# A change to a kernel

A Trainium2 kernel in raw Bass. Each change is traced through the code before it is run; then its result is given, and at the end why.

## The inputs

The reference program's inputs, by name, type and shape:

~~~text
x: float32 [4, 1024, 512]
ctx_1024: float32 [4, 1024, 512]
L0_xattn_Wq: float32 [512, 512]
L0_xattn_bq: float32 [512]
L0_xattn_Wk: float32 [512, 512]
L0_xattn_bk: float32 [512]
L0_xattn_Wv: float32 [512, 512]
L0_xattn_bv: float32 [512]
L0_xattn_Wo: float32 [512, 512]
L0_xattn_bo: float32 [512]
L0_xattn_gamma: float32 [512]
L0_xattn_beta: float32 [512]
L1_xattn_gamma: float32 [512]
L1_xattn_beta: float32 [512]
~~~

## The kernel

This version passes the check below.

~~~python
from contextlib import ExitStack
import concourse.bass as bass
from concourse import mybir
F32 = mybir.dt.float32
F32R = mybir.dt.float32r
ALU = mybir.AluOpType
ACT = mybir.ActivationFunctionType
AX = mybir.AxisListType
class Stream:
    def __init__(self, engine, sem):
        self.engine, self.sem, self.count, self.seen = engine, sem, 0, {}
    def wait(self, *marks):
        for sem, value in marks:
            if self.seen.get(id(sem), 0) < value:
                self.seen[id(sem)] = value
                self.engine.wait_ge(sem, value)
    def do(self, instruction):
        instruction(self.engine)
    def mark(self, instruction):
        self.count += 1
        instruction(self.engine).then_inc(self.sem, 1)
        return self.sem, self.count
class Landing:
    def __init__(self, sem):
        self.sem, self.count = sem, 0
    def dma(self, stream, start):
        self.count += 16
        stream.do(lambda e: start(e).then_inc(self.sem, 16))
    def mark(self):
        return self.sem, self.count
def build(nc, x, xT, ctx, ctxT, WqT, bq, WkT, bk, WvT, bv, WoT, bo, gamma0, beta0, gamma1, beta1, out):
    B, S, D = x.shape
    P = nc.NUM_PARTITIONS
    DK = 32
    QUAD = P // DK
    G = D // P
    CH = 256
    NC = S // CH
    TPC = CH // P
    KT = S // P
    STEPS = KT
    HALF = 512
    SCALE = float(DK) ** -0.5
    LN_EPS, ATTN_EPS = 1e-5, 1e-6
    LEAD = 3
    LAG = 5
    NQ, NP, NSTAGE = 3, 7, 2
    SPLIT = 3 * DK
    ROWS = SPLIT + 2 * QUAD
    UNITS = NC * G
    with ExitStack() as c:
        def sb(name, shape, dt=F32):
            return c.enter_context(nc.sbuf_tensor(name, shape, dt))
        def ps(name, cols):
            return c.enter_context(nc.psum_tensor(name, [P, cols], F32))
        def sem(name):
            return c.enter_context(nc.semaphore(name))
        wq = sb("wq", [P, G, D])
        wo = sb("wo", [P, G, D])
        k_stack = sb("k_stack", [P, G * QUAD, S], F32R)
        q_stack = sb("q_stack", [P, NQ, QUAD, CH], F32R)
        v_sb = sb("v_sb", [P, KT, D])
        xT_sb = sb("xT_sb", [P, 2, G, CH])
        stage_h = sb("stage_h", [P, NSTAGE, CH], F32R)
        stage_l = sb("stage_l", [P, NSTAGE, CH], F32R)
        outT = sb("outT", [P, 2, G, CH])
        kv_sb = sb("kv_sb", [P, G, D])
        ksum_sb = sb("ksum_sb", [P, D])
        x_nat = sb("x_nat", [P, 2, D])
        y_sb = sb("y_sb", [P, D])
        x1_sb = sb("x1_sb", [P, D])
        e_sb = sb("e_sb", [P, 2, D])
        phi_sb = sb("phi_sb", [P, D])
        phiT_sb = sb("phiT_sb", [P, D])
        rows_sb = {n: sb(n + "_row", [P, D]) for n in ("bv", "bo", "gamma0", "beta0", "gamma1", "beta1")}
        bq_col = sb("bq_col", [P, G])
        bk_col = sb("bk_col", [P, G])
        ident = sb("ident", [P, P])
        ones = sb("ones", [P, P])
        onehot = sb("onehot", [P, QUAD])
        maxes = sb("maxes", [P, 2, 2, TPC, QUAD])
        max_row = sb("max_row", [P, TPC, QUAD])
        neg_max = sb("neg_max", [P, 2, TPC, 2 * QUAD], F32R)
        stats = sb("stats", [P, 6])
        mean_var = sb("mean_var", [P, 2])
        var_eps = sb("var_eps", [P, 1])
        neg_mean = sb("neg_mean", [P, 1])
        rstd = sb("rstd", [P, 1])
        shift = sb("shift", [P, 1])
        minus_half = sb("minus_half", [P, 1])
        z_sb = sb("z_sb", [P, 3])
        den_inverse = sb("den_inverse", [P, CH // DK])
        with ExitStack() as early:
            def sb_early(name, shape, dt=F32):
                return early.enter_context(nc.sbuf_tensor(name, shape, dt))
            wk = sb_early("wk", [P, G, D])
            wv = sb_early("wv", [P, G, D])
            ctxT_sb = sb_early("ctxT_sb", [P, G, S])
            k_high = sb_early("k_high", [P, HALF], F32R)
            k_low = sb_early("k_low", [P, HALF], F32R)
        p_ring = sb("p_ring", [P, NP, QUAD * CH])
        pair_sum = sb("pair_sum", [P, 2, QUAD * CH])
        quad_sum = sb("quad_sum", [P, QUAD * CH])
        scoreT = [ps(f"scoreT{i}", HALF) for i in range(3)]
        score = [ps(f"score{i}", HALF) for i in range(3)]
        acc = ps("acc", HALF)
        misc = ps("misc", HALF)
        pe, act, dve, pool, sp = (Stream(engine, sem(name)) for engine, name in (
            (nc.tensor, "pe"), (nc.scalar, "act"), (nc.vector, "dve"), (nc.gpsimd, "pool"), (nc.sync, "sp")))
        land = {n: Landing(sem("dma_" + n)) for n in
                ("wq", "wo", "wk0", "wk1", "wk2", "wk3", "wv", "rows", "cols", "xT0", "xT1", "ctxT0", "ctxT1",
                 "x_nat0", "x_nat1", "out0", "out1")}
        free = {}
        def released(name):
            return free.get(name, [])
        cleared = pool.mark(lambda e: e.memset(ident[:], 0.0))
        hot_cleared = pool.mark(lambda e: e.memset(onehot[:], 0.0))
        pool.wait(cleared)
        ident_ready = pool.mark(lambda e: e.affine_select(
            out=ident[:], in_=ident[:], compare_op=ALU.not_equal, fill=1.0, base=0,
            pattern=[[-1, P]], channel_multiplier=1))
        hot = hot_cleared
        for r in range(2):
            pool.wait(hot)
            hot = pool.mark(lambda e, r=r: e.affine_select(
                out=onehot[:], in_=onehot[:], compare_op=ALU.not_equal, fill=1.0,
                base=-(SPLIT + r * QUAD), pattern=[[-1, QUAD]], channel_multiplier=1))
        ones_ready = pool.mark(lambda e: e.memset(ones[:], 1.0))
        half_ready = pool.mark(lambda e: e.memset(minus_half[:], -0.5))
        dve.wait(hot)
        for g in range(G):
            hot_ready = dve.mark(lambda e, g=g: e.tensor_copy(
                k_stack[SPLIT:ROWS, g * QUAD:(g + 1) * QUAD, :],
                onehot[SPLIT:ROWS, :].unsqueeze(2).to_broadcast([2 * QUAD, QUAD, S])))
        for dst, src in ((bq_col, bq), (bk_col, bk)):
            land["cols"].dma(sp, lambda e, d=dst, s=src: e.dma_start(
                d[:], s.rearrange("(t p) -> p t", p=P), allow_slow_non_contiguous=True))
        land_cols = land["cols"].mark()
        land_rows = (land["rows"].sem, 6 * 16)
        def load_rest():
            for name, src in (("bv", bv), ("bo", bo), ("gamma0", gamma0), ("beta0", beta0),
                              ("gamma1", gamma1), ("beta1", beta1)):
                land["rows"].dma(sp, lambda e, n=name, s=src: e.dma_start(
                    rows_sb[n][:], s.partition_broadcast(P)))
            land["wq"].dma(sp, lambda e: e.dma_start(wq[:], WqT.rearrange("(t p) n -> p t n", p=P)))
            land["wo"].dma(sp, lambda e: e.dma_start(wo[:], WoT.rearrange("(t p) n -> p t n", p=P)))
            load_xT(0)
            load_xT(1)
        n_stage = [0]
        stage_land = [Landing(sem(f"dma_stage{i}")) for i in range(NSTAGE + 1)]
        def project_split(weight, bias, src, g, bank, bank_name, high_out, low_out, landed):
            pe.wait(*released(bank_name))
            for t in range(G - 1):
                pe.do(lambda e: e.matmul(bank, weight[:, t, g * P:(g + 1) * P], src[:, t, :],
                                         start=t == 0, stop=False))
                if t % 2:
                    yield
            projected = pe.mark(lambda e: e.matmul(bank, weight[:, G - 1, g * P:(g + 1) * P], src[:, G - 1, :],
                                                   start=False, stop=True))
            yield
            act.wait(projected, land_cols, *landed)
            high = act.mark(lambda e: e.activation(high_out, bank, ACT.Identity, bias=bias[:, g:g + 1]))
            yield
            dve.wait(projected, high, *landed)
            low = dve.mark(lambda e: e.scalar_tensor_tensor(
                out=low_out, in0=bank, scalar=bias[:, g:g + 1], in1=high_out.bitcast(F32),
                op0=ALU.add, op1=ALU.subtract))
            free[bank_name] = [high, low]
            yield projected, high, low
        def stack(high_src, low_src, high, low, parts, dst, landing):
            sp.wait(high, low)
            for j in range(QUAD):
                for r, part in enumerate(parts):
                    src = high_src if part == "h" else low_src
                    landing.dma(sp, lambda e: e.dma_start(
                        dst(j)[r * DK:(r + 1) * DK, :].bitcast(F32), src[j * DK:(j + 1) * DK, :].bitcast(F32)))
            return landing.mark()
        xT_ready, q_staged, q_ready = {}, {}, {}
        scores2_done = {}
        score1_done = {}
        def load_xT(chunk):
            b, k = divmod(chunk, NC)
            i = chunk % 2
            sp.wait(*released(f"xT{i}"))
            land[f"xT{i}"].dma(sp, lambda e: e.dma_start(
                xT_sb[:, i, :, :], xT[b, :, k * CH:(k + 1) * CH].rearrange("(t p) n -> p t n", p=P)))
            xT_ready[chunk] = land[f"xT{i}"].mark()
        def project_q(unit):
            chunk, g = divmod(unit, G)
            pe.wait(land["wq"].mark(), xT_ready[chunk])
            slot = n_stage[0] % NSTAGE
            n_stage[0] += 1
            for marks in project_split(
                wq, bq_col, xT_sb[:, chunk % 2, :, :], g, misc[:, 0:CH], "misc",
                stage_h[:, slot, :], stage_l[:, slot, :],
                    [stage_land[slot].mark(), stage_land[0].mark()]):
                yield
            projected, high, low = marks
            q_staged[unit] = slot, high, low
            if g == G - 1:
                free[f"xT{chunk % 2}"] = [projected]
                if chunk + 2 < B * NC:
                    load_xT(chunk + 2)
        def stack_q(unit):
            slot, high, low = q_staged[unit]
            i = unit % NQ
            sp.wait(*released(f"q_stack{i}"))
            q_ready[unit] = stack(stage_h[:, slot, :], stage_l[:, slot, :], high, low, "hhl",
                                  lambda j: q_stack[:, i, j, :], stage_land[slot])
        k_ready, v_ready, kv_ready = {}, {}, {}
        spare = [("scoreT0", scoreT[0]), ("scoreT1", scoreT[1]), ("scoreT2", scoreT[2]), ("acc", acc)]
        def first_queries(unit):
            yield from project_q(unit)
            stack_q(unit)
        def keys_and_values(b, fill):
            sp.wait(*released("p_ring"))
            turned = lambda w, g: w[:, g * P:(g + 1) * P].rearrange("(t p) n -> p t n", p=P)
            wk_ready, wv_ready, loaded = [], [], []
            def load_wk(g):
                land[f"wk{g}"].dma(sp, lambda e: e.dma_start(wk[:, :, g * P:(g + 1) * P], turned(WkT, g)))
                wk_ready.append(land[f"wk{g}"].mark())
            def load_ctxT(h):
                cols = slice(h * HALF, (h + 1) * HALF)
                land[f"ctxT{h}"].dma(sp, lambda e: e.dma_start(
                    ctxT_sb[:, :, cols], ctxT[b, :, cols].rearrange("(t p) n -> p t n", p=P)))
                loaded.append(land[f"ctxT{h}"].mark())
            load_wk(0)
            load_ctxT(0)
            load_ctxT(1)
            land["wv"].dma(sp, lambda e: e.dma_start(wv[:], WvT.rearrange("(t p) n -> p t n", p=P)))
            for g in range(1, G):
                load_wk(g)
            if b == 0:
                load_rest()
            n = 0
            for g in range(G):
                for h in range(S // HALF):
                    name, bank = spare[n % len(spare)]
                    n += 1
                    if h == 0:
                        high_out, low_out = (s[:].rearrange("p a n -> p (a n)") for s in (stage_h, stage_l))
                        landing, landed = stage_land[0], [stage_land[0].mark(), stage_land[1].mark()]
                    else:
                        high_out, low_out = k_high[:], k_low[:]
                        landing, landed = stage_land[2], [stage_land[2].mark(), *released("p_ring")]
                    pe.wait(wk_ready[g], loaded[h])
                    *_, (_, high, low) = project_split(wk, bk_col, ctxT_sb[:, :, h * HALF:(h + 1) * HALF], g,
                                                 bank[:], name, high_out, low_out, landed)
                    sp.wait(*released("k_stack"))
                    k_ready[b, g] = k_ready.get((b, g), []) + [
                        stack(high_out, low_out, high, low, "hlh",
                              lambda j: k_stack[:, g * QUAD + j, h * HALF:(h + 1) * HALF], landing)]
                    fill(3)
                for t in range(g * KT // G, (g + 1) * KT // G):
                    name, bank = spare[n % len(spare)]
                    n += 1
                    pe.wait(land["wv"].mark(), *loaded, *released(name))
                    for f in range(G):
                        step = lambda e, f=f: e.matmul(bank[:], ctxT_sb[:, f, t * P:(t + 1) * P],
                                                       wv[:, f, :], start=f == 0, stop=f == G - 1)
                        pe.do(step) if f < G - 1 else None
                    projected = pe.mark(step)
                    dve.wait(projected, land_rows, *released("v_sb"))
                    v_ready[b] = dve.mark(lambda e: e.tensor_tensor(
                        v_sb[:, t, :], bank[:], rows_sb["bv"][:], ALU.add))
                    free[name] = [v_ready[b]]
                    fill(3)
                if b == 0 and g > 0:
                    for _ in first_queries(g - 1):
                        pass
            free["early"] = [projected, *(mark for g in range(G) for mark in k_ready[b, g])]
        def elu(src, src_ready, e_tile, e_name, dst, dst_name):
            act.wait(*src_ready, *released(e_name))
            below = act.mark(lambda e: e.activation(e_tile, src, ACT.Relu, scale=-1.0))
            yield
            act.wait(below)
            grown = act.mark(lambda e: e.activation(e_tile, e_tile, ACT.Exp, scale=-1.0))
            yield
            act.wait(grown)
            less = act.mark(lambda e: e.activation(e_tile, e_tile, ACT.Copy, bias=-1.0))
            yield
            yield
            dve.wait(less, *src_ready, *released(dst_name))
            done = dve.mark(lambda e: e.scalar_tensor_tensor(
                out=dst, in0=src, scalar=0.0, in1=e_tile, op0=ALU.max, op1=ALU.add))
            free[e_name] = [done]
            yield done
        featured = {}
        def features(b, t):
            i = t % 2
            sp.wait(*released(f"x_nat{i}"))
            ctx_nat = x_nat[:, i, :]
            land[f"x_nat{i}"].dma(sp, lambda e: e.dma_start(ctx_nat, ctx[b, t * P:(t + 1) * P, :]))
            loaded = land[f"x_nat{i}"].mark()
            yield
            name, dst = (("phi", phi_sb), ("phiT", phiT_sb))[i]
            for done in elu(ctx_nat, [loaded], e_sb[:, i, :], f"e{i}", dst[:], name):
                yield
            featured[b, t] = loaded, done
        def linear_sums(b, fill_pass1):
            banks = [scoreT[0], scoreT[1], scoreT[2], acc]
            for t in range(KT):
                i = t % 2
                name, phi = (("phi", phi_sb), ("phiT", phiT_sb))[i]
                pe.wait(*featured[b, t], ones_ready, *released("misc"),
                        *released("scoreT0"), *released("scoreT1"), *released("scoreT2"), *released("acc"))
                for d in range(G):
                    pe.do(lambda e, d=d: e.matmul(banks[d][:], phi[:, d * P:(d + 1) * P], x_nat[:, i, :],
                                                  start=t == 0, stop=t == KT - 1))
                summed = pe.mark(lambda e: e.matmul(misc[:], ones[:], phi[:],
                                                    start=t == 0, stop=t == KT - 1))
                free[name] = [summed]
                free[f"x_nat{i}"] = [summed]
                fill_pass1(t)
                if t + 2 < KT:
                    for _ in features(b, t + 2):
                        pass
            act.wait(summed, *released("kv"))
            dve.wait(summed, *released("kv"))
            kept = [act.mark(lambda e, d=d: e.activation(kv_sb[:, d, :], banks[d][:], ACT.Copy))
                    for d in range(G)]
            sums = dve.mark(lambda e: e.tensor_copy(ksum_sb[:], misc[:]))
            for name, mark in zip(("scoreT0", "scoreT1", "scoreT2", "acc", "misc"), (*kept, sums)):
                free[name] = [mark]
            kv_ready[b] = [kept[3], sums]
            return summed
        n_score = [0]
        shift_ready = {}
        maxed = {}
        def pass1(b, unit, i, h):
            j, t = divmod(i, TPC)
            g = unit % G
            slot = n_score[0] % 3
            n_score[0] += 1
            pe.wait(q_ready[unit], *k_ready[b, g], *released(f"score{slot}"))
            scored = pe.mark(lambda e: e.matmul(
                score[slot][:], q_stack[0:SPLIT, unit % NQ, j, t * P:(t + 1) * P],
                k_stack[0:SPLIT, g * QUAD + j, h * HALF:(h + 1) * HALF], start=True, stop=True))
            dve.wait(scored, *released(f"maxes{unit % 2}"))
            maxed[unit] = dve.mark(lambda e: e.reduce_max(
                maxes[:, unit % 2, h, t, j:j + 1], score[slot][:], AX.X))
            free[f"score{slot}"] = [maxed[unit]]
        def split_max(unit):
            u = unit % 2
            dve.wait(maxed[unit])
            whole = dve.mark(lambda e: e.tensor_tensor(max_row[:], maxes[:, u, 0], maxes[:, u, 1], ALU.max))
            free[f"maxes{u}"] = [whole]
            dve.wait(whole, *released(f"neg_max{u}"))
            high = dve.mark(lambda e: e.tensor_scalar(
                neg_max[:, u, :, 0:QUAD], max_row[:], -1.0, None, ALU.mult))
            dve.wait(high)
            return dve.mark(lambda e: e.scalar_tensor_tensor(
                out=neg_max[:, u, :, QUAD:2 * QUAD], in0=max_row[:], scalar=-1.0,
                in1=neg_max[:, u, :, 0:QUAD].bitcast(F32), op0=ALU.mult, op1=ALU.subtract))
        def place_max(unit, split):
            u, slot = unit % 2, n_score[0] % 3
            n_score[0] += 1
            pe.wait(split, ident_ready, *released(f"score{slot}"))
            for t in range(TPC):
                step = lambda e, t=t: e.matmul(
                    score[slot][SPLIT:ROWS, t * P:(t + 1) * P], neg_max[:, u, t, :].bitcast(F32), ident[:],
                    start=True, stop=True, tile_position=(0, SPLIT))
                pe.do(step) if t < TPC - 1 else None
            turned = pe.mark(step)
            free[f"neg_max{u}"] = [turned]
            act.wait(turned, *released(f"q_stack{unit % NQ}"))
            shift_ready[unit] = act.mark(lambda e: e.activation(
                q_stack[SPLIT:ROWS, unit % NQ, :, :],
                score[slot][SPLIT:ROWS, 0:CH].unsqueeze(1).to_broadcast([2 * QUAD, QUAD, CH]), ACT.Copy))
            free[f"score{slot}"] = [shift_ready[unit]]
        exped = {}
        paired = {}
        quads = {}
        p_free = {}
        def pass2(b, unit, kt, n, h):
            g = unit % G
            i = (2 * n + h) % 3
            pe.wait(shift_ready[unit], hot_ready, *released(f"scoreT{i}"))
            for j in range(2 * h, 2 * h + 2):
                step = lambda e: e.matmul(
                    scoreT[i][:, (j % 2) * CH:(j % 2 + 1) * CH],
                    k_stack[0:ROWS, g * QUAD + j, kt * P:(kt + 1) * P],
                    q_stack[0:ROWS, unit % NQ, j, :], start=True, stop=True)
                pe.do(step) if j % 2 == 0 else None
            scored = pe.mark(step)
            act.wait(scored, *p_free.get(n - NP, released("early")))
            exped[n] = act.mark(lambda e: e.activation(
                p_ring[:, n % NP, h * HALF:(h + 1) * HALF], scoreT[i][:], ACT.Exp, scale=SCALE))
            free[f"scoreT{i}"] = [exped[n]]
            scores2_done[unit] = scored
            free[f"q_stack{unit % NQ}"] = [scored]
        def add_pair(n):
            i = (n // 2) % 2
            pool.wait(exped[n], *released(f"pair{i}"), *released("early"))
            paired[n // 2] = pool.mark(lambda e: e.tensor_tensor(
                pair_sum[:, i, :], p_ring[:, (n - 1) % NP, :], p_ring[:, n % NP, :], ALU.add))
        def add_quad(n, h):
            cols = slice(h * HALF, (h + 1) * HALF)
            dve.wait(paired[n // 2], *released("quad"), *released("early"))
            quads[n // 4] = dve.mark(lambda e: e.tensor_tensor(
                quad_sum[:, cols], pair_sum[:, 0, cols], pair_sum[:, 1, cols], ALU.add))
            free["pair0"] = free["pair1"] = [quads[n // 4]]
        def value_product(b, unit, kt, n):
            pe.wait(exped[n], v_ready[b])
            if kt == 0:
                pe.wait(*released("acc"))
            for j in range(QUAD):
                head = (unit % G) * QUAD + j
                step = lambda e, j=j, head=head: e.matmul(
                    acc[j * DK:(j + 1) * DK, 0:CH], v_sb[:, kt, head * DK:(head + 1) * DK],
                    p_ring[:, n % NP, j * CH:(j + 1) * CH], start=kt == 0, stop=kt == KT - 1,
                    tile_position=(0, j * DK), skip_group_check=True)
                pe.do(step) if j < QUAD - 1 else None
            used = pe.mark(step)
            p_free[n] = [used, paired[n // 2]]
            return used
        def denominator(unit, n, last):
            pe.wait(quads[n // 4], ones_ready)
            for j in range(QUAD):
                step = lambda e, j=j: e.matmul(
                    acc[j * DK:(j + 1) * DK, CH:2 * CH], ones[:, 0:DK], quad_sum[:, j * CH:(j + 1) * CH],
                    start=False, stop=last, tile_position=(0, j * DK), skip_group_check=True)
                pe.do(step) if j < QUAD - 1 else None
            summed = pe.mark(step)
            free["quad"] = [summed]
            return summed
        out_done = {}
        def normalise(b, unit, summed):
            chunk, g = b * NC + unit // G % NC, unit % G
            i = chunk % 2
            dve.wait(summed, *released(f"outT{i}"))
            turned = dve.mark(lambda e: e.transpose(outT[:, i, g, :], acc[:, CH:2 * CH]))
            dve.wait(turned)
            inverse = dve.mark(lambda e: e.reciprocal(
                den_inverse[:], outT[:, i, g, :].rearrange("p (a b) -> p a b", b=DK)[:, :, 0]))
            dve.wait(inverse)
            back = dve.mark(lambda e: e.transpose(
                outT[:, i, g, :].rearrange("p (a b) -> p a b", b=DK),
                den_inverse[:].unsqueeze(2).to_broadcast([P, CH // DK, DK])))
            dve.wait(back)
            out_done[chunk] = dve.mark(lambda e: e.tensor_tensor(
                outT[:, i, g, :], acc[:, 0:CH], outT[:, i, g, :], ALU.mult))
            free["acc"] = [out_done[chunk]]
        def layer_norm(src, ready, gamma, beta, scratch, dst, dst_name):
            dve.wait(ready)
            counted = dve.mark(lambda e: e.bn_stats(stats[:], src))
            dve.wait(counted)
            aggregated = dve.mark(lambda e: e.bn_aggr(mean_var[:], stats[:]))
            dve.wait(aggregated)
            dve.do(lambda e: e.tensor_scalar(neg_mean[:], mean_var[:, 0:1], -1.0, None, ALU.mult))
            added = dve.mark(lambda e: e.tensor_scalar(var_eps[:], mean_var[:, 1:2], LN_EPS, None, ALU.add))
            yield
            pool.wait(added, half_ready)
            root = pool.mark(lambda e: e.tensor_tensor(rstd[:], var_eps[:], minus_half[:], ALU.pow))
            pool.wait(root)
            offset = pool.mark(lambda e: e.tensor_tensor(shift[:], neg_mean[:], rstd[:], ALU.mult))
            yield
            yield
            act.wait(offset)
            normal = act.mark(lambda e: e.activation(scratch, src, ACT.Identity, scale=rstd[:], bias=shift[:]))
            yield
            pool.wait(normal)
            scaled = pool.mark(lambda e: e.tensor_tensor(scratch, scratch, rows_sb[gamma][:], ALU.mult))
            yield
            pool.wait(scaled, *released(dst_name))
            yield pool.mark(lambda e: e.tensor_tensor(dst, scratch, rows_sb[beta][:], ALU.add))
        n_nat = [0]
        def finish_chunk(chunk):
            b, k = divmod(chunk, NC)
            for t in range(TPC):
                token = k * CH + t * P
                i = n_nat[0] % 2
                n_nat[0] += 1
                sp.wait(*released(f"x_nat{i}"))
                land[f"x_nat{i}"].dma(sp, lambda e: e.dma_start(x_nat[:, i, :], x[b, token:token + P, :]))
                loaded = land[f"x_nat{i}"].mark()
                pool.wait(loaded, land_rows)
                biased = pool.mark(lambda e: e.tensor_tensor(
                    x_nat[:, i, :], x_nat[:, i, :], rows_sb["bo"][:], ALU.add))
                yield
                pe.wait(out_done[chunk], land["wo"].mark(), *released("misc"))
                misc_open[0] = True
                for g in range(G):
                    step = lambda e: e.matmul(misc[:], outT[:, chunk % 2, g, t * P:(t + 1) * P],
                                              wo[:, g, :], start=g == 0, stop=g == G - 1)
                    if g < G - 1:
                        pe.do(step)
                        yield
                projected = pe.mark(step)
                free[f"outT{chunk % 2}"] = [projected]
                yield
                yield
                dve.wait(projected, biased, *released("y"))
                y = dve.mark(lambda e: e.tensor_tensor(y_sb[:], misc[:], x_nat[:, i, :], ALU.add))
                free["misc"] = [y]
                misc_open[0] = False
                free[f"x_nat{i}"] = [y]
                yield
                x1 = None
                for x1 in layer_norm(y_sb[:], y, "gamma0", "beta0", y_sb[:], x1_sb[:], "x1"):
                    yield
                free["y"] = [x1]
                yield
                for phi in elu(x1_sb[:], [x1], e_sb[:, 0, :], "e0", phi_sb[:], "phi"):
                    yield
                yield
                dve.wait(phi, *kv_ready[b])
                dotted = dve.mark(lambda e: e.tensor_tensor_reduce(
                    out=e_sb[:, 1, :], in0=phi_sb[:], in1=ksum_sb[:], scale=1.0, scalar=0.0,
                    op0=ALU.mult, op1=ALU.add, accum_out=z_sb[:, 0:1]))
                dve.wait(dotted)
                shifted = dve.mark(lambda e: e.tensor_scalar(z_sb[:, 1:2], z_sb[:, 0:1], ATTN_EPS, None, ALU.add))
                dve.wait(shifted)
                z = dve.mark(lambda e: e.reciprocal(z_sb[:, 2:3], z_sb[:, 1:2]))
                yield
                pe.wait(phi, ident_ready, *released("misc"))
                for d in range(G):
                    step = lambda e, d=d: e.matmul(
                        misc[:, d * P:(d + 1) * P], phi_sb[:, d * P:(d + 1) * P], ident[:],
                        start=True, stop=True, is_transpose=True)
                    pe.do(step) if d < G - 1 else None
                turned = pe.mark(step)
                misc_open[0] = True
                free["phi"] = [turned, dotted]
                yield
                act.wait(turned, *released("phiT"))
                kept = act.mark(lambda e: e.activation(phiT_sb[:], misc[:], ACT.Copy))
                free["misc"] = [kept]
                misc_open[0] = False
                yield
                yield
                pe.wait(kept, *kv_ready[b], *released("misc"))
                misc_open[0] = True
                for d in range(G):
                    step = lambda e: e.matmul(misc[:], phiT_sb[:, d * P:(d + 1) * P], kv_sb[:, d, :],
                                              start=d == 0, stop=d == G - 1)
                    if d < G - 1:
                        pe.do(step)
                        yield
                attended = pe.mark(step)
                free["phiT"] = [attended]
                free["kv"] = [attended, dotted]
                yield
                yield
                dve.wait(attended, z, x1, *released("y"))
                y = dve.mark(lambda e: e.scalar_tensor_tensor(
                    out=y_sb[:], in0=misc[:], scalar=z_sb[:, 2:3], in1=x1_sb[:], op0=ALU.mult, op1=ALU.add))
                free["misc"] = [y]
                misc_open[0] = False
                free["x1"] = [y]
                yield
                for result in layer_norm(y_sb[:], y, "gamma1", "beta1", y_sb[:], x_nat[:, i, :], f"x_nat{i}"):
                    yield
                free["y"] = [result]
                sp.wait(result)
                land[f"out{i}"].dma(sp, lambda e: e.dma_start(out[b, token:token + P, :], x_nat[:, i, :]))
                free[f"x_nat{i}"] = [land[f"out{i}"].mark()]
                yield
        background = []
        urgent = []
        misc_open = [False]
        def fill(pieces=1):
            for _ in range(pieces):
                queue = urgent if urgent and not misc_open[0] or not background else background
                if not queue:
                    return
                if next(queue[0], "done") == "done":
                    queue.pop(0)
        for b in range(B):
            background.extend(features(b, t) for t in range(2))
            keys_and_values(b, fill)
            while background or urgent:
                fill()
            first = b * UNITS
            total = UNITS * STEPS
            splits = {}
            def pass1_half(m, h):
                unit = m // STEPS
                if m % STEPS == 1 and h == 0 and 1 < m <= total + 1:
                    place_max(first + unit - 1, splits[unit - 1])
                if m < total:
                    pass1(b, first + unit, m % STEPS, h)
                    if m % STEPS == STEPS - 1 and h == 1:
                        splits[unit] = split_max(first + unit)
            ahead = list(range(2 * (STEPS + LEAD)))
            def pass1_ahead(t):
                for _ in range(3 if t < KT - 1 else len(ahead)):
                    if ahead:
                        pass1_half(*divmod(ahead.pop(0), 2))
            linear_sums(b, pass1_ahead)
            last_value = None
            for n in range(total + LAG + 2):
                unit, kt = first + n // STEPS, n % STEPS
                pass1_half(n + STEPS + LEAD, 0)
                if n < total:
                    pass2(b, unit, kt, n, 0)
                fill()
                quad = n - 3
                if quad % 4 == 3 and 0 <= quad < total:
                    add_quad(quad, 0)
                for value in {0: [], 1: [n - LAG - 1, n - LAG]}.get((n - LAG) % STEPS, [n - LAG]):
                    if 0 <= value < total:
                        last_value = value_product(b, first + value // STEPS, value % STEPS, value)
                pass1_half(n + STEPS + LEAD, 1)
                if n < total:
                    pass2(b, unit, kt, n, 1)
                if quad % 4 == 3 and 0 <= quad < total:
                    add_quad(quad, 1)
                pair = n - 1
                if pair % 2 and 0 < pair < total:
                    add_pair(pair)
                fill()
                summed = n - LAG
                if summed % 4 == 3 and 0 <= summed < total:
                    divisors = denominator(first + summed // STEPS, summed, summed % STEPS == STEPS - 1)
                    if summed % STEPS == STEPS - 1:
                        normalise(b, summed // STEPS, divisors)
                        if (summed // STEPS) % G == G - 1:
                            background.append(finish_chunk(b * NC + summed // STEPS // G))
                fresh = unit + NQ
                if n < total and fresh < B * UNITS:
                    if kt == 2:
                        urgent.append(project_q(fresh))
                    if kt == STEPS - 1:
                        while urgent:
                            fill()
                        stack_q(fresh)
                fill()
            free["k_stack"] = [scores2_done[first + UNITS - 1]]
            free["v_sb"] = [last_value]
            free["p_ring"] = [last_value, quads[total // 4 - 1], paired[total // 2 - 1], *free["quad"]]
            p_free.clear()
        while background:
            fill()
        sp.wait(land["out0"].mark(), land["out1"].mark())
def kernel(x, ctx_1024, L0_xattn_Wq, L0_xattn_bq, L0_xattn_Wk, L0_xattn_bk, L0_xattn_Wv, L0_xattn_bv,
           L0_xattn_Wo, L0_xattn_bo, L0_xattn_gamma, L0_xattn_beta, L1_xattn_gamma, L1_xattn_beta):
    import numpy as np
    import concourse.bacc as bacc
    from concourse.bass_utils import run_bass_kernel_spmd
    def turned(a):
        return np.ascontiguousarray(np.swapaxes(np.asarray(a), -1, -2))
    ins = {
        "x_in": x, "xT_in": turned(x), "ctx_in": ctx_1024, "ctxT_in": turned(ctx_1024),
        "WqT_in": turned(L0_xattn_Wq), "bq_in": L0_xattn_bq, "WkT_in": turned(L0_xattn_Wk), "bk_in": L0_xattn_bk,
        "WvT_in": turned(L0_xattn_Wv), "bv_in": L0_xattn_bv, "WoT_in": turned(L0_xattn_Wo), "bo_in": L0_xattn_bo,
        "gamma0_in": L0_xattn_gamma, "beta0_in": L0_xattn_beta,
        "gamma1_in": L1_xattn_gamma, "beta1_in": L1_xattn_beta,
    }
    nc = bacc.Bacc("TRN2", target_bir_lowering=False, num_devices=1)
    arrays = {n: np.ascontiguousarray(a) for n, a in ins.items()}
    aps = [nc.dram_tensor(n, a.shape, mybir.dt.from_np(a.dtype), kind="ExternalInput").ap() for n, a in arrays.items()]
    res = nc.dram_tensor("res_out", arrays["x_in"].shape, F32, kind="ExternalOutput").ap()
    build(nc, *aps, res)
    return run_bass_kernel_spmd(nc, [arrays], core_ids=[0]).results[0]["res_out"]
~~~

## The check

Each version is built for the chip and then run in the instruction-level simulator with its race detector on. The run must end, and the outputs must be finite and agree with the reference within bounds. A version can fail by a data race, a semaphore race, a deadlock, NaN or inf, wrong values, a read of memory that it has not written, or a refusal by the build. The simulator fills memory that was never written with NaN and refuses most reads of bytes that still belong to an earlier tile.

## Change 1, to the kernel above

~~~diff
--- before.py
+++ after.py
@@ -72,9 +72,10 @@
         e_sb = sb("e_sb", [P, 2, D])
         phi_sb = sb("phi_sb", [P, D])
         phiT_sb = sb("phiT_sb", [P, D])
-        rows_sb = {n: sb(n + "_row", [P, D]) for n in ("bv", "bo", "gamma0", "beta0", "gamma1", "beta1")}
+        rows_sb = {n: sb(n + "_row", [P, D]) for n in ("bo", "gamma0", "beta0", "gamma1", "beta1")}
         bq_col = sb("bq_col", [P, G])
         bk_col = sb("bk_col", [P, G])
+        bv_col = sb("bv_col", [P, G])
         ident = sb("ident", [P, P])
         ones = sb("ones", [P, P])
         onehot = sb("onehot", [P, QUAD])
@@ -89,6 +90,7 @@
         shift = sb("shift", [P, 1])
         minus_half = sb("minus_half", [P, 1])
         z_sb = sb("z_sb", [P, 3])
+        den_rows = sb("den_rows", [P, CH])
         den_inverse = sb("den_inverse", [P, CH // DK])
         with ExitStack() as early:
             def sb_early(name, shape, dt=F32):
@@ -132,13 +134,13 @@
             hot_ready = dve.mark(lambda e, g=g: e.tensor_copy(
                 k_stack[SPLIT:ROWS, g * QUAD:(g + 1) * QUAD, :],
                 onehot[SPLIT:ROWS, :].unsqueeze(2).to_broadcast([2 * QUAD, QUAD, S])))
-        for dst, src in ((bq_col, bq), (bk_col, bk)):
+        for dst, src in ((bq_col, bq), (bk_col, bk), (bv_col, bv)):
             land["cols"].dma(sp, lambda e, d=dst, s=src: e.dma_start(
                 d[:], s.rearrange("(t p) -> p t", p=P), allow_slow_non_contiguous=True))
         land_cols = land["cols"].mark()
-        land_rows = (land["rows"].sem, 6 * 16)
+        land_rows = (land["rows"].sem, 5 * 16)
         def load_rest():
-            for name, src in (("bv", bv), ("bo", bo), ("gamma0", gamma0), ("beta0", beta0),
+            for name, src in (("bo", bo), ("gamma0", gamma0), ("beta0", beta0),
                               ("gamma1", gamma1), ("beta1", beta1)):
                 land["rows"].dma(sp, lambda e, n=name, s=src: e.dma_start(
                     rows_sb[n][:], s.partition_broadcast(P)))
@@ -212,6 +214,22 @@
         def first_queries(unit):
             yield from project_q(unit)
             stack_q(unit)
+        def fold_value_bias():
+            dve.wait(land_cols)
+            spread = dve.mark(lambda e: e.tensor_copy(
+                x1_sb[:].rearrange("p (g n) -> p g n", g=G), bv_col[:].unsqueeze(2).to_broadcast([P, G, P])))
+            pe.wait(spread, land["wo"].mark(), *released("misc"))
+            for g in range(G):
+                step = lambda e: e.matmul(misc[:], x1_sb[:, g * P:(g + 1) * P], wo[:, g, :],
+                                          start=g == 0, stop=g == G - 1)
+                pe.do(step) if g < G - 1 else None
+            passed = pe.mark(step)
+            free["x1"] = [passed]
+            dve.wait(passed, land_rows)
+            folded = dve.mark(lambda e: e.tensor_tensor(
+                rows_sb["bo"][:], misc[:], rows_sb["bo"][:], ALU.add))
+            free["misc"] = [folded]
+            return folded
         def keys_and_values(b, fill):
             sp.wait(*released("p_ring"))
             turned = lambda w, g: w[:, g * P:(g + 1) * P].rearrange("(t p) n -> p t n", p=P)
@@ -260,9 +278,8 @@
                                                        wv[:, f, :], start=f == 0, stop=f == G - 1)
                         pe.do(step) if f < G - 1 else None
                     projected = pe.mark(step)
-                    dve.wait(projected, land_rows, *released("v_sb"))
-                    v_ready[b] = dve.mark(lambda e: e.tensor_tensor(
-                        v_sb[:, t, :], bank[:], rows_sb["bv"][:], ALU.add))
+                    dve.wait(projected, *released("v_sb"))
+                    v_ready[b] = dve.mark(lambda e: e.tensor_copy(v_sb[:, t, :], bank[:]))
                     free[name] = [v_ready[b]]
                     fill(3)
                 if b == 0 and g > 0:
@@ -340,22 +357,26 @@
             maxed[unit] = dve.mark(lambda e: e.reduce_max(
                 maxes[:, unit % 2, h, t, j:j + 1], score[slot][:], AX.X))
             free[f"score{slot}"] = [maxed[unit]]
+        splits = {}
         def split_max(unit):
             u = unit % 2
             dve.wait(maxed[unit])
             whole = dve.mark(lambda e: e.tensor_tensor(max_row[:], maxes[:, u, 0], maxes[:, u, 1], ALU.max))
             free[f"maxes{u}"] = [whole]
+            yield
             dve.wait(whole, *released(f"neg_max{u}"))
             high = dve.mark(lambda e: e.tensor_scalar(
                 neg_max[:, u, :, 0:QUAD], max_row[:], -1.0, None, ALU.mult))
+            yield
             dve.wait(high)
-            return dve.mark(lambda e: e.scalar_tensor_tensor(
+            splits[unit] = dve.mark(lambda e: e.scalar_tensor_tensor(
                 out=neg_max[:, u, :, QUAD:2 * QUAD], in0=max_row[:], scalar=-1.0,
                 in1=neg_max[:, u, :, 0:QUAD].bitcast(F32), op0=ALU.mult, op1=ALU.subtract))
-        def place_max(unit, split):
+            yield
+        def place_max(unit):
             u, slot = unit % 2, n_score[0] % 3
             n_score[0] += 1
-            pe.wait(split, ident_ready, *released(f"score{slot}"))
+            pe.wait(splits[unit], ident_ready, *released(f"score{slot}"))
             for t in range(TPC):
                 step = lambda e, t=t: e.matmul(
                     score[slot][SPLIT:ROWS, t * P:(t + 1) * P], neg_max[:, u, t, :].bitcast(F32), ident[:],
@@ -425,22 +446,31 @@
             free["quad"] = [summed]
             return summed
         out_done = {}
-        def normalise(b, unit, summed):
+        def normalise(b, unit, value_sum, divisors):
             chunk, g = b * NC + unit // G % NC, unit % G
             i = chunk % 2
-            dve.wait(summed, *released(f"outT{i}"))
-            turned = dve.mark(lambda e: e.transpose(outT[:, i, g, :], acc[:, CH:2 * CH]))
+            dve.wait(divisors, *released("den_rows"))
+            turned = dve.mark(lambda e: e.transpose(den_rows[:], acc[:, CH:2 * CH]))
+            act.wait(turned, value_sum, *released(f"outT{i}"))
+            kept = act.mark(lambda e: e.activation(outT[:, i, g, :], acc[:, 0:CH], ACT.Copy))
+            free["acc"] = [kept]
+            yield
             dve.wait(turned)
             inverse = dve.mark(lambda e: e.reciprocal(
-                den_inverse[:], outT[:, i, g, :].rearrange("p (a b) -> p a b", b=DK)[:, :, 0]))
+                den_inverse[:], den_rows[:].rearrange("p (a b) -> p a b", b=DK)[:, :, 0]))
+            yield
             dve.wait(inverse)
             back = dve.mark(lambda e: e.transpose(
-                outT[:, i, g, :].rearrange("p (a b) -> p a b", b=DK),
+                den_rows[:].rearrange("p (a b) -> p a b", b=DK),
                 den_inverse[:].unsqueeze(2).to_broadcast([P, CH // DK, DK])))
-            dve.wait(back)
+            yield
+            dve.wait(back, kept)
             out_done[chunk] = dve.mark(lambda e: e.tensor_tensor(
-                outT[:, i, g, :], acc[:, 0:CH], outT[:, i, g, :], ALU.mult))
-            free["acc"] = [out_done[chunk]]
+                outT[:, i, g, :], outT[:, i, g, :], den_rows[:], ALU.mult))
+            free["den_rows"] = [out_done[chunk]]
+            if g == G - 1:
+                background.append(finish_chunk(chunk))
+            yield
         def layer_norm(src, ready, gamma, beta, scratch, dst, dst_name):
             dve.wait(ready)
             counted = dve.mark(lambda e: e.bn_stats(stats[:], src))
@@ -465,6 +495,7 @@
             pool.wait(scaled, *released(dst_name))
             yield pool.mark(lambda e: e.tensor_tensor(dst, scratch, rows_sb[beta][:], ALU.add))
         n_nat = [0]
+        bias_folded = []
         def finish_chunk(chunk):
             b, k = divmod(chunk, NC)
             for t in range(TPC):
@@ -474,7 +505,7 @@
                 sp.wait(*released(f"x_nat{i}"))
                 land[f"x_nat{i}"].dma(sp, lambda e: e.dma_start(x_nat[:, i, :], x[b, token:token + P, :]))
                 loaded = land[f"x_nat{i}"].mark()
-                pool.wait(loaded, land_rows)
+                pool.wait(loaded, bias_folded[0])
                 biased = pool.mark(lambda e: e.tensor_tensor(
                     x_nat[:, i, :], x_nat[:, i, :], rows_sb["bo"][:], ALU.add))
                 yield
@@ -508,8 +539,10 @@
                 dotted = dve.mark(lambda e: e.tensor_tensor_reduce(
                     out=e_sb[:, 1, :], in0=phi_sb[:], in1=ksum_sb[:], scale=1.0, scalar=0.0,
                     op0=ALU.mult, op1=ALU.add, accum_out=z_sb[:, 0:1]))
+                yield
                 dve.wait(dotted)
                 shifted = dve.mark(lambda e: e.tensor_scalar(z_sb[:, 1:2], z_sb[:, 0:1], ATTN_EPS, None, ALU.add))
+                yield
                 dve.wait(shifted)
                 z = dve.mark(lambda e: e.reciprocal(z_sb[:, 2:3], z_sb[:, 1:2]))
                 yield
@@ -559,6 +592,11 @@
         background = []
         urgent = []
         misc_open = [False]
+        prompt = []
+        def advance():
+            for chain in list(prompt):
+                if next(chain, "done") == "done":
+                    prompt.remove(chain)
         def fill(pieces=1):
             for _ in range(pieces):
                 queue = urgent if urgent and not misc_open[0] or not background else background
@@ -569,19 +607,21 @@
         for b in range(B):
             background.extend(features(b, t) for t in range(2))
             keys_and_values(b, fill)
+            if b == 0:
+                bias_folded.append(fold_value_bias())
             while background or urgent:
                 fill()
             first = b * UNITS
             total = UNITS * STEPS
-            splits = {}
             def pass1_half(m, h):
                 unit = m // STEPS
                 if m % STEPS == 1 and h == 0 and 1 < m <= total + 1:
-                    place_max(first + unit - 1, splits[unit - 1])
+                    place_max(first + unit - 1)
                 if m < total:
                     pass1(b, first + unit, m % STEPS, h)
                     if m % STEPS == STEPS - 1 and h == 1:
-                        splits[unit] = split_max(first + unit)
+                        prompt.append(split_max(first + unit))
+                advance()
             ahead = list(range(2 * (STEPS + LEAD)))
             def pass1_ahead(t):
                 for _ in range(3 if t < KT - 1 else len(ahead)):
@@ -595,28 +635,27 @@
                 if n < total:
                     pass2(b, unit, kt, n, 0)
                 fill()
-                quad = n - 3
-                if quad % 4 == 3 and 0 <= quad < total:
-                    add_quad(quad, 0)
                 for value in {0: [], 1: [n - LAG - 1, n - LAG]}.get((n - LAG) % STEPS, [n - LAG]):
                     if 0 <= value < total:
                         last_value = value_product(b, first + value // STEPS, value % STEPS, value)
                 pass1_half(n + STEPS + LEAD, 1)
                 if n < total:
                     pass2(b, unit, kt, n, 1)
+                quad = n - 3
+                if quad % 4 == 3 and 0 <= quad < total:
+                    add_quad(quad, 0)
+                fill()
+                summed = n - LAG
+                if summed % 4 == 3 and 0 <= summed < total:
+                    divisors = denominator(first + summed // STEPS, summed, summed % STEPS == STEPS - 1)
+                    if summed % STEPS == STEPS - 1:
+                        prompt.append(normalise(b, summed // STEPS, last_value, divisors))
                 if quad % 4 == 3 and 0 <= quad < total:
                     add_quad(quad, 1)
                 pair = n - 1
                 if pair % 2 and 0 < pair < total:
                     add_pair(pair)
                 fill()
-                summed = n - LAG
-                if summed % 4 == 3 and 0 <= summed < total:
-                    divisors = denominator(first + summed // STEPS, summed, summed % STEPS == STEPS - 1)
-                    if summed % STEPS == STEPS - 1:
-                        normalise(b, summed // STEPS, divisors)
-                        if (summed // STEPS) % G == G - 1:
-                            background.append(finish_chunk(b * NC + summed // STEPS // G))
                 fresh = unit + NQ
                 if n < total and fresh < B * UNITS:
                     if kt == 2:
@@ -626,6 +665,8 @@
                             fill()
                         stack_q(fresh)
                 fill()
+            while prompt:
+                advance()
             free["k_stack"] = [scores2_done[first + UNITS - 1]]
             free["v_sb"] = [last_value]
             free["p_ring"] = [last_value, quads[total // 4 - 1], paired[total // 2 - 1], *free["quad"]]
~~~

### Trace

1. The diff, in order.
 - `bv_row` [P,512] goes. `bv_col` [P,4] and `den_rows` [P,256] arrive.
 - `cols` now takes three DMAs. `land_rows` becomes `5 * 16`, and `load_rest` loads five rows.
 - `fold_value_bias` uses x1_sb, wo, bank misc and the `bo` row.
 - The V projection ends in `tensor_copy` and drops the wait on `land_rows`.
 - `split_max` becomes a generator that fills a build-wide `splits`. `place_max` reads that dict.
 - `normalise` becomes a generator: den_rows, an ACT copy of acc into outT, and it now appends `finish_chunk`.
 - `finish_chunk` waits on `bias_folded[0]` and gains two yields.
 - `prompt` and `advance` are new. `fold_value_bias` is called at b == 0.
 - The main loop moves add_quad and denominator and has one extra `fill()`. A drain of `prompt` follows it.

2. Space. Per partition, 2048 bytes leave and 1024 + 16 arrive, so SBUF use shrinks. No PSUM bank is added.

3. Semaphore totals. Rows: five names give 80, and `5 * 16` is 80. Cols: `land["cols"].mark()` is taken after three DMAs, so 48. Both are full totals, so no partial count can satisfy them. The DVE wait on `land_rows` removed from the V path guarded only the `bv` row, which no longer exists.

4. Algebra of the fold. `bv_col[p,g]` is bv[g·128+p]. The copy spreads it over 128 columns of x1_sb, and the matmul with `wo[:, g, :]` sums bv[g·128+p]·WoT[g·128+p, n] in every output row. Attention weights divided by their own sum add up to 1, so the V bias passes through as this constant. The values agree up to rounding.

5. Ordering of the fold. Is x1_sb or misc still busy? At b == 0 no finish_chunk exists, so x1_sb is untouched. misc was last used by `first_queries(2)`, and `released("misc")` holds its high and low marks. `land["wo"].mark()` is read after `load_rest`, so it is 16. Late binding of `g` is harmless: `pe.mark(step)` runs with g = 3, the step that the loop skipped. The add has one PSUM input and one SBUF input, and DVE waits on `passed` and 80 rows.

6. Pool formerly waited for all rows before reading bo, gamma and beta. It now waits for `bias_folded[0]`. DVE waited for `land_rows` before making that mark, so the other four rows are covered through it. The list is filled before any finish_chunk starts.

7. split_max timing. With STEPS = 8, unit 0 ends at m=7, h=1: append, then `advance()` issues `whole`. m=8,h=0 issues `high`; m=8,h=1 sets `splits[0]`. m=9,h=0 calls `place_max(0)`, after the key exists. At the end, m=total-1, total and total+1 follow the same pattern. For b=1 the keys are global, `first + unit`, on both sides.

8. Can max_row be overwritten early? `whole` of unit u+1 waits for `maxed[u+1]`, a DVE mark later than `low` of unit u, so the previous readers have completed. `high` waits `whole`, and `low` waits `high`. neg_max is still guarded by `turned` of unit u-2.

9. normalise timing against acc. `summed` = 7 falls at n=12, and the generator is appended there without running. Does the next unit reach acc before `free["acc"]` changes? At n=13, `(n - LAG) % 8` is 0, so no value product is issued, and `pass1_half(...,0)` advances to the first yield, which sets `free["acc"] = [kept]`. At n=14 values 8 and 9 are issued, and kt=0 waits for `kept`. The order holds.

10. acc readers. DVE `turned` waits for the last denominator; ACT `kept` waits `turned` and `value_sum`. The two engines therefore never share the bank at once, and releasing acc on `kept` covers both reads. `last_value` is bound when the generator is created, and at n=12 it is value 7. The final multiply reads only SBUF: outT after `kept`, den_rows after `back`.

11. den_rows and den_inverse. `turned` writes all 256 columns; the denominators cover all four quadrants. `inverse` waits `turned`, `back` waits `inverse`, and the next `turned` waits `out_done`, itself after `back`. The fp32 DVE transposes keep their old shapes.

12. outT reuse. ACT now writes it. `released(outT{i})` must name the reader from chunk c-2. Fills per iteration are now four, so 128 per chunk of 32 iterations. finish_chunk takes 39 yields per token tile, about 80 pieces, plus about 20 for four project_q. It finishes within a chunk, before chunk c first copies at n=32c+13. That reader had waited for `out_done`, so earlier DVE writes are ordered too.

13. The last unit: its denominator is at n=total+4, and the advances at total+5 and total+6 run all four stages. The loop ends at total+6, and `while prompt` exhausts the generators. finish_chunk is appended after the g=3 multiply, so `out_done[chunk]` names the final one.

14. The moved quad and denominator. add_quad runs at n ≡ 2 mod 4, denominator at n ≡ 0 mod 4, so they never meet in one iteration. The denominator for `summed` comes two iterations after both halves. add_pair at n ≡ 2 still follows `add_quad(quad, 1)`, which sets the pair release. Value kt=0 is issued at value+6, ahead of pass2 at value+7, which looks up `p_free`.

15. misc with the new yields around `shifted` and `z`. `misc_open` is false there, so project_q may run between them; the transposes afterwards wait for `released("misc")`. z_sb has no other user. The extra `fill()` obeys the same gate.

16. Deadlock. Every wait, including those on `kept`, `splits` and `folded`, names a mark already issued in the single program order. Such waits cannot form a cycle.

17. Weighing. No fault was found. The riskiest new access is the ACT read of acc beside the DVE transpose and the next unit's matmuls; `act.wait(turned, value_sum, ...)` and `free["acc"] = [kept]`, set at n=13 before the products of n=14, close it. The forecast is a pass.

Verdict before the run: it passes the check (chance of passing: 90 in 100).

### Result

The version passed the check.

## Why change 1 passed

A near version failed with a data race:

~~~text
PsumBankConflict: PSUM bank conflict (core 0): DVE READ(acc) and the earlier Activation READ(acc) both use PSUM bank 6, partitions 0-31, and nothing orders them: the earlier instruction is Activation instruction #70 and engine DVE is only synchronized with Activation instructions through #67.
Prior Instruction I-1067 : ACT Activation wait:S[pe]>=116 out=[dt.float32@outT_set:[[2048, 128], [1, 256]]] in=[dt.float32@acc_set:[[512, 128], [1, 256]], 0, 1, 0] func=ActivationFunctionType.Copy  update:S[act]++1
Current Instruction I-1065 : DVE StreamTranspose out=[dt.float32@den_rows_set:[[256, 128], [1, 256]]] in=[dt.float32@acc_set+256:[[512, 128], [1, 256]]]  update:S[dve]++1
~~~

From that version to this one:

~~~diff
--- before.py
+++ after.py
@@ -452,7 +452,7 @@
             dve.wait(divisors, *released("den_rows"))
             turned = dve.mark(lambda e: e.transpose(den_rows[:], acc[:, CH:2 * CH]))
-            act.wait(divisors, value_sum, *released(f"outT{i}"))
+            act.wait(turned, value_sum, *released(f"outT{i}"))
             kept = act.mark(lambda e: e.activation(outT[:, i, g, :], acc[:, 0:CH], ACT.Copy))
-            free["acc"] = [turned, kept]
+            free["acc"] = [kept]
             yield
             dve.wait(turned)
~~~

The easiest place to break was the new evacuation of `acc`. DVE transposes `acc[:, CH:2 * CH]` while ACT now copies `acc[:, 0:CH]`. The columns are disjoint, but both lie in one PSUM bank. The deciding rule is stated by the Trainium skill's PSUM page and by the message: two engines on the same bank and quadrant must be ordered, even when both only read.

`act.wait(turned, value_sum, ...)` orders them, because ACT starts only after the transpose's mark. The near version had `act.wait(divisors, value_sum, ...)`. Both reads then waited only for PE, which is the `S[pe]>=116` on I-1067. The detector paired that ACT copy with the DVE transpose I-1065 on bank 6: the copy is Activation instruction #70, and DVE was synchronized only through #67.

Since `kept` now follows `turned`, `free["acc"] = [kept]` covers both reads before the next unit's products. In the kernel before the change, DVE made every read in `normalise`, so its own queue kept them apart. On silicon the unordered pair would likely raise a collision and return wrong data (not run).

On a chip. No chip run of this version is shown, and a pass in the simulator leaves that open.

The trace in hindsight. The forecast was right. Step 10 decided it: it saw that ACT waits for `turned`, so the two engines never share the bank, and that `kept` alone may release `acc`. Step 9 added the timing: the generator is appended at n=12, sets the release at n=13, and the products of values 8 and 9 come at n=14. Recounting confirms 80 and 48 for the DMA totals, 39 yields per token tile, 128 fills per chunk, and four advances at total+5 and total+6. The pass settles, for the simulator only, the open doubts about reuse of `outT` and the reordered quad sums.

To carry over. When part of a PSUM bank's evacuation moves to a second engine, check that the two engines' accesses are ordered with each other, not only after the matmuls, even for reads of disjoint columns. Then check that the bank's release mark follows both reads.
